# A change to a kernel

A Trainium2 kernel in raw Bass. Each change is traced through the code before it is run; then its result is given, and at the end why.

## The inputs

From the reference program:

~~~python
kernel_name = 'mk_seq_postln_d1_jaxref_r4_fa6ba5'
~~~

The reference program's inputs, by name, type and shape:

~~~text
L0_attn_x: float32 [8, 512, 512]
L0_attn_wq: float32 [512, 2048]
L0_attn_wk: float32 [512, 512]
L0_attn_wv: float32 [512, 512]
L0_attn_wo: float32 [2048, 512]
L0_ffn_gate_w: float32 [8, 512]
L0_ffn_W: float32 [512, 512]
L0_ffn_atoms: float32 [64, 4096]
L0_ffn_expert_atom_weights: float32 [8, 64]
L0_ffn_importance: float32 [8, 4096]
L0_ffn_mask_idx: int32 [4096]
~~~

## The kernel

This version passes the check below. Parts that the changes do not touch are left out, as marked.

~~~python
from contextlib import ExitStack
import concourse.bass as bass
from concourse import mybir
F32 = mybir.dt.float32
F32R = mybir.dt.float32r
BF16 = mybir.dt.bfloat16
I32 = mybir.dt.int32
U32 = mybir.dt.uint32
ALU = mybir.AluOpType
ACT = mybir.ActivationFunctionType
AX = mybir.AxisListType
P = 128
NB, T, DM = 8, 512, 512
# ... lines 14 to 18 left out
NE, NA, NS = 8, 64, 4096
NJ = NS // P
QUAD = 4
NT = NB * TT
# ... lines 23 to 25 left out
CAP = NB * T
ETILES = CAP // P
TILES = (2 * CAP + NE * (P - 1)) // P
GROUP = 4
TURNS = -(-TILES // GROUP)
JT = GROUP * TURNS
P_SHIFT = P.bit_length() - 1
PLACE_SHIFT = (NE * ETILES).bit_length() - 1
SHIFT = DM.bit_length() - 1
# ... lines 35 to 42 left out
class Routing:
    def __init__(self, sb, sem, psum, r_dram, x1_dram, table):
        self.psum, self.r_dram, self.x1_dram, self.table = psum, r_dram, x1_dram, table
# ... lines 46 to 56 left out
        self.number = sb("route_number", [P, NE])
        self.expert = sb("route_expert", [P, 2])
        self.rank = sb("route_rank", [P, 2])
# ... lines 60 to 62 left out
        self.rank_i = sb("route_rank_i", [P, 2], I32)
        self.tile_i = sb("route_tile_i", [P, 2], I32)
# ... lines 65 to 76 stand in the diff
        self.s_var = sem("route_var")
        self.s_rstd_ready = sem("route_rstd_ready")
# ... lines 79 to 86 left out
        self.s_placed = sem("route_placed")
        self.s_token_copied = sem("route_token_copied")
    def place_early(self, sb):
        self.gate = sb("route_gate", [P, NE, DM])
        self.rows = sb("route_rows", [P, DM])
        self.product = sb("route_product", [P, 2, DM])
class First:
    def __init__(self, sb, sem):
        self.x_in = sb("x_in", [P, TT, DM])
# ... lines 96 to 98 left out
        self.wo_raw = sb("wo_raw", [P, G, DM])
# ... lines 100 to 107 left out
def build(nc, x, wq, wk, wv, wo, gate_w, w_ffn, atoms, eaw, importance, mask_idx, out):
    r_dram = nc.dram_tensor("attn_residual", (NT - TT, P, DM), F32, kind="Internal").ap()
    d_dram = nc.dram_tensor("expert_weights", (DM * DM + P, NE), F32, kind="Internal").ap()
# ... lines 111 to 119 stand in the diff
    wo_v = wo.rearrange("(h p) n -> p h n", p=P)
    with ExitStack() as top:
        def sem(name):
            return top.enter_context(nc.semaphore(name))
        ident = top.enter_context(nc.sbuf_tensor("ident", [P, P], F32))
        lower = top.enter_context(nc.sbuf_tensor("lower", [P, P], F32))
        upper = top.enter_context(nc.sbuf_tensor("upper", [P, P], F32))
        ones = top.enter_context(nc.sbuf_tensor("ones", [P, P], F32))
        psum = top.enter_context(nc.psum_tensor("psum", [P, 8, 512], F32))
        causal = top.enter_context(nc.sbuf_tensor("causal", [P, T], F32))
        row_i = top.enter_context(nc.sbuf_tensor("row_i", [P, NJ], I32))
        entry_sum = top.enter_context(nc.sbuf_tensor("entry_sum", [P, NJ, NE], F32))
        s_passed = sem("waits_passed")
        def sb(name, shape, dt=F32):
            return top.enter_context(nc.sbuf_tensor(name, shape, dt))
        R = Routing(sb, sem, psum, r_dram, x1_dram, table)
        y_acc = top.enter_context(nc.sbuf_tensor("y_acc", [P, TT, DM], F32))
        with ExitStack() as early:
            def early_sb(name, shape, dt=F32):
                return early.enter_context(nc.sbuf_tensor(name, shape, dt))
            F = First(early_sb, sem)
            R.place_early(early_sb)
            expert_entries(nc, sem, psum, ident, causal, lower, upper, ones, R, F, row_i, entry_sum, d_dram,
                           x_rows, wq_v, wk_v, wv_v, gate_w, w_ffn, atoms, eaw, importance, mask_idx)
            attention(nc, sem, s_passed, psum, ident, causal, upper, ones, R, F, row_i, entry_sum, y_acc, x_rows,
                      r_store, d_dram, wq_v, wk_v, wo_v)
        experts(nc, sem, s_passed, psum, ident, upper, ones, R, y_acc, gate_w, d_dram, y_dram)
        combine(nc, sem, s_passed, R, y_dram, out_rows)
def route_load(sp, R, tt, row):
    wait_apart(sp, R.s_x1_out, 16 * (tt + 1), R.passed)
    wait_apart(sp, R.s_ranks_read, tt + 1, R.passed)
    sp.dma_start(R.rows[:], row).then_inc(R.s_rows_in, 16)
def route_store(sp, R, tt, row):
    wait_apart(sp, R.s_x1_ready, tt + 1, R.passed)
    sp.dma_start(row, R.rows[:]).then_inc(R.s_x1_out, 16)
def route_rstd(pool, R, tt):
    wait_apart(pool, R.s_var, tt + 1, R.passed)
# ... lines 157 to 165 stand in the diff
                                in_=R.slot[:, k], in_offset=None).then_inc(R.s_placed, 16)
def route_exp(act, R, tt):
# ... lines 168 to 175 left out
def route_step(dve, R, tt, k, ins):
    ins.then_inc(R.s_chain, 1)
    wait_apart(dve, R.s_chain, tt * CHAIN + k, R.passed)
def route_variance(dve, R, tt):
# ... lines 180 to 182 left out
    dve.tensor_scalar(R.var_eps[:], R.mean_var[:, 1:2], EPS, None, ALU.add).then_inc(R.s_var, 1)
def route_normalize(dve, R, tt):
    dve.wait_ge(R.s_rstd_ready, tt + 1)
    dve.tensor_scalar(R.rows[:], R.rows[:], R.mean_var[:, 0:1], R.rstd[:], ALU.subtract, ALU.mult).then_inc(R.s_x1_ready, 1)
    dve.wait_ge(R.s_x1_ready, tt + 1)
def route_logits(dve, R, tt, experts):
    for e in experts:
        dve.tensor_tensor_reduce(R.product[:, e % 2], R.rows[:], R.gate[:, e], 1.0, 0.0, ALU.mult, ALU.add,
                                 R.logits[:, e:e + 1]).then_inc(R.s_chain, 1)
        if e:
            wait_apart(dve, R.s_chain, tt * CHAIN + 2 + e, R.passed)
def route_best(dve, R, tt):
    step = lambda k, ins: route_step(dve, R, tt, k, ins)
    wait_apart(dve, R.s_chain, tt * CHAIN + 10, R.passed)
# ... lines 197 to 200 left out
    step(14, dve.tensor_copy(R.expert[:], R.best_at[:, 0:2]))
def route_chosen(dve, R, tt):
    step = lambda k, ins: route_step(dve, R, tt, k, ins)
    for k in range(2):
        last = dve.tensor_scalar(R.chosen[:, k], R.number[:], R.expert[:, k:k + 1], None, ALU.is_equal)
    step(15, last)
# ... lines 207 to 213 stand in the diff
    dve.wait_ge(R.s_placed, 32 * (tt + 1))
    dve.tensor_copy(R.slot[:, 0, 1:2].bitcast(F32), R.share_sum[:])
    dve.tensor_tensor(R.slot[:, 1, 1:2].bitcast(F32), R.share_sum[:], R.gap[:, 1:2], ALU.mult)
def route_ranked(dve, R, tt, bank):
# ... lines 218 to 220 left out
    wait_apart(dve, R.s_ranks_read, tt + 2, R.passed)
    step(18, dve.tensor_tensor(R.counts[:], R.counts[:], R.chosen[:, 2], ALU.add))
    for k in range(2):
        step(19 + k, dve.tensor_tensor_reduce(R.product8[:, k], R.ranks[:], R.chosen[:, k], 1.0, 0.0, ALU.mult, ALU.add,
                                              R.rank[:, k:k + 1]))
    step(21, dve.tensor_copy(R.rank_i[:], R.rank[:]))
def route_places(dve, R, tt):
    step = lambda k, ins: route_step(dve, R, tt, k, ins)
    step(22, dve.tensor_scalar(R.tile_i[:], R.rank_i[:], P_SHIFT, None, ALU.logical_shift_right))
# ... lines 230 to 236 stand in the diff
    src = wk_v[:, :, bass.ds(g * HD, HD)] if j == 0 else wq_v[:, :, bass.ds((g * G + j - 1) * HD, HD)]
    sp.dma_start(F.w_raw[:, j], src).then_inc(F.s_w_in[j], 16)
def split_slot(pool, F, j, k, passed):
    pool_round(pool, F.w_hi[:, j], F.w_raw[:, j]).then_inc(F.s_pool_step, 1)
    wait_apart(pool, F.s_pool_step, k + 1, passed)
# ... lines 242 to 259 left out
def expert_entries(nc, sem, psum, ident, causal, lower, upper, ones, R, F, row_i, entry_sum, d_dram, x_rows,
                   wq_v, wk_v, wv_v, gate_w, w_ffn, atoms, eaw, importance, mask_idx):
    with ExitStack() as ctx:
        def sb(name, shape, dt=F32):
            return ctx.enter_context(nc.sbuf_tensor(name, shape, dt))
        idx_i, idx_r_i, idx_c_i = sb("idx_i", [P, NJ], I32), sb("idx_r_i", [P, NJ], I32), sb("idx_c_i", [P, NJ], I32)
        idx_f, row_f, dup, gap_f = sb("idx_f", [P, NJ]), sb("row_f", [P, NJ]), sb("dup", [P, NJ]), sb("gap_f", [P, NJ])
# ... lines 267 to 273 stand in the diff
        atoms_sb, imp_sb = sb("atoms_sb", [NA, NS]), sb("imp_sb", [NE, NS])
        w_sb, wT = sb("w_sb", [P, TT, DM]), sb("wT", [P, C, DM])
        fill_sb = sb("fill_sb", [P, 2, DM * NE])
# ... lines 277 to 290 left out
        def _(sp):
# ... lines 292 to 298 left out
            for c in range(C):
                sp.wait_ge(s_fill, c + 1)
                sp.dma_start(d_dram[c * P * DM:(c + 1) * P * DM, :].rearrange("(p r) e -> p (r e)", p=P),
# ... lines 302 to 305 left out
        def _(pool):
            pool.dma_start(idx_i[:], mask_idx.rearrange("(p j) -> p j", p=P)).then_inc(s_idx_in, 16)
            pool.dma_start(eaw_sb[:], eaw).then_inc(s_eaw_in, 16)
            pool.dma_start(R.gate[:].rearrange("p e d -> p (e d)"),
                           gate_w.rearrange("e d -> (e d)").unsqueeze(0).broadcast_to([P, NE * DM])).then_inc(s_gate_in, 16)
            pool.memset(ident[:], 0.0).then_inc(s_const_step, 1)
            pool.memset(ones[:], 1.0)
# ... lines 313 to 319 stand in the diff
            pool.affine_select(out=ident[:], in_=ident[:], compare_op=ALU.not_equal, fill=1.0, base=0,
                               pattern=[[-1, P]], channel_multiplier=1).then_inc(s_const, 1)
            pool.affine_select(out=causal[:, T - P:T], in_=causal[:, T - P:T], compare_op=ALU.is_ge, fill=MASKED, base=0,
                               pattern=[[-1, P]], channel_multiplier=1).then_inc(s_const, 1)
            pool.affine_select(out=lower[:], in_=lower[:], compare_op=ALU.is_gt, fill=0.0, base=0,
# ... lines 325 to 338 stand in the diff
                    pool.wait_ge(s_fill_out[c % 2], 16)
                pool_round(pool, fill_sb[:, c % 2].rearrange("p (r e) -> p r e", e=NE),
                                 wT[:, c, :].unsqueeze(2).broadcast_to([P, DM, NE])).then_inc(s_fill, 1)
                for j in {1: (0, 1, 2), 2: (3, 4)}.get(c, ()):
                    pool.wait_ge(F.s_w_in[j], 16)
                    split_slot(pool, F, j, j, R.passed)
            pool.wait_ge(s_gate_in, 16)
            pool.wait_ge(R.s_placed, 32)
# ... lines 347 to 399 left out
        def _(dve):
            chain = 0
            def after(ins):
                nonlocal chain
                chain += 1
                ins.then_inc(s_chain, 1)
                dve.wait_ge(s_chain, chain)
# ... lines 407 to 417 left out
            dve.tensor_scalar(eaw_e[:], eaw_e[:], small[:, 2:3], None, ALU.mult).then_inc(s_mix, 1)
            after(dve.tensor_tensor(row_f[:], idx_r_i[:], idx_c_i[:], ALU.add))
            dve.wait_ge(s_const, 1)
            for c in range(C):
# ... lines 422 to 426 left out
                dve.tensor_tensor(wT[:, c, c * P:(c + 1) * P], psum[:, c, c * P:(c + 1) * P], ident[:], ALU.add).then_inc(s_wT, 1)
# ... lines 428 to 431 left out
            dve.tensor_scalar(gap_f[:], row_f[:], -1.0, spare_f[:, 0:1], ALU.mult, ALU.add).then_inc(s_gap, 1)
            flat = entry[:].rearrange("p j e -> p (j e)")
# ... lines 434 to 438 left out
            dve.tensor_tensor(flat, psum[:, 6, 0:NJ * NE], flat, ALU.mult).then_inc(s_entry, 1)
# ... lines 440 to 442 left out
            for q in range(NJ // QUAD):
# ... lines 444 to 446 left out
                dve.tensor_tensor(same[:, q % 2], psum[:, (5, 7)[q % 2], :].rearrange("p (j n) -> p j n", n=P),
                                  idx_f[:, QUAD * q:QUAD * (q + 1)].unsqueeze(2).broadcast_to([P, QUAD, P]),
                                  ALU.is_equal).then_inc(s_same, 1)
# ... lines 450 to 452 left out
                dve.tensor_tensor(same_lower[:, q % 2], same[:, q % 2], lower[:].unsqueeze(1).broadcast_to([P, QUAD, P]),
                                  ALU.mult).then_inc(s_same_lower, 1)
# ... lines 455 to 464 left out
def wait_apart(eng, semaphore, count, passed):
    eng.wait_ge(semaphore, count)
    eng.sem_inc(passed, 1)
# ... lines 468 to 480 left out
def attention(nc, sem, s_passed, psum, ident, causal, upper, ones, R, F, row_i, entry_sum, y_acc, x_rows, r_store,
              d_dram, wq_v, wk_v, wo_v):
    with ExitStack() as ctx:
        def sb(name, shape, dt=F32):
            return ctx.enter_context(nc.sbuf_tensor(name, shape, dt))
# ... lines 486 to 500 left out
        row_now = sb("row_now", [P, 1], I32)
# ... lines 502 to 508 left out
        s_norm = sem("probs_normalized")
# ... lines 510 to 518 left out
        s_y, s_y_acc = sem("y_tiles_ready"), sem("y_tiles_added")
# ... lines 520 to 522 left out
        def _(sp):
# ... lines 524 to 535 left out
            def iteration(b, g, it, kind, route):
                if route:
                    wait_apart(sp, s_r_out, 16 * b, s_passed)
# ... lines 539 to 552 left out
                if kind == "batch":
                    wait_apart(sp, s_y_acc, TT + (it + 1) * TT, s_passed)
                    sp.dma_start(r_store[bass.ds(b, 1)].rearrange("a p t d -> (a p) t d"), y_acc[:]).then_inc(s_r_out, 16)
                    wait_apart(sp, s_seed, b + 2, s_passed)
                    wait_apart(sp, s_xt, (b + 2) * C, s_passed)
                    sp.dma_start(x_in[:], x_rows[bass.ds(next_batch(b), 1)].rearrange("a p t d -> (a p) t d")).then_inc(s_x_in, 16)
# ... lines 559 to 563 left out
            sp.wait_ge(R.s_x1_out, 16 * (NT - TT + 1))
        @block.gpsimd
        def _(pool):
            def split_v(g, k):
                src = v_raw[:, :, bass.ds(g * HD, HD)]
                pool.tensor_copy(v_hi[:], src).then_inc(s_pool_step, 1)
                wait_apart(pool, s_pool_step, k + 1, s_passed)
                pool.tensor_tensor(v_lo[:], src, v_hi[:].bitcast(F32), ALU.subtract).then_inc(s_vg, 1)
            def split_wo(h, it, k):
                wait_apart(pool, s_wo_in[h], 16 * (it + 1), s_passed)
                pool_round(pool, wo_hi[:, h], wo_raw[:, h]).then_inc(s_pool_step, 1)
                wait_apart(pool, s_pool_step, k + 1, s_passed)
                pool.tensor_tensor(wo_lo[:, h], wo_raw[:, h], wo_hi[:, h].bitcast(F32), ALU.subtract).then_inc(s_wo, 1)
            def normalize(n, buf):
                wait_apart(pool, s_inv, n + 1, s_passed)
                for i in range(TT):
                    a = ROW_AT[i]
                    p = probs[:, buf, a:a + (i + 1) * P]
                    last = pool.tensor_scalar(p, p, row_inv[:, buf, i:i + 1], 1.0, ALU.mult, ALU.mult)
                last.then_inc(s_norm, 1)
            def slot(it_next, j, k):
                wait_apart(pool, s_w_in[j], 16 * (it_next + 1), s_passed)
                if j == 0:
                    wait_apart(pool, s_k, it_next, s_passed)
                else:
                    wait_apart(pool, s_q, (it_next - 1) * G + j, s_passed)
# ... lines 590 to 597 left out
            def iteration(b, g, it, kind, route):
# ... lines 599 to 623 left out
                wait_apart(pool, s_scatter, 16 * (it + 1), s_passed)
                pool.tensor_copy(row_now[:], row_i[:, bass.ds(it, 1)]).then_inc(s_entry, 1)
                pool.tensor_copy(entry_now[:], entry_sum[:, bass.ds(it, 1), :].rearrange("p a e -> p (a e)")).then_inc(s_entry, 1)
                wait_apart(pool, s_entry, 2 * it + 2, s_passed)
                pool.indirect_dma_start(out=d_dram, out_offset=bass.IndirectOffsetOnAxis(ap=row_now[:, 0:1], axis=0),
                                        in_=entry_now[:], in_offset=None, compute_op=ALU.add).then_inc(s_scatter, 16)
# ... lines 630 to 633 left out
                if kind == "group":
                    wait_apart(pool, s_o, n0 + G, s_passed)
# ... lines 636 to 642 left out
                if kind == "batch":
                    wait_apart(pool, s_x_in, 16 * (b + 2), s_passed)
                    wait_apart(pool, s_r_out, 16 * (b + 1), s_passed)
                    pool_round(pool, y_acc[:], x_in[:]).then_inc(s_seed, 1)
                    wait_apart(pool, s_v_raw, (b + 2) * TT, s_passed)
                    split_v(0, k0 + k)
            pool.dma_start(d_dram[DM * DM:DM * DM + P, :], entry_sum[:, 0, :]).then_inc(s_scatter, 16)
            run(pool, iteration)
            pool.wait_ge(s_scatter, 16 * (NIT + 1))
            pool.wait_ge(R.s_placed, 32 * (NT - TT + 1))
        @block.tensor
        def _(pe):
# ... lines 655 to 669 left out
            def transposes(n, buf, units):
                if 0 in units:
                    pe.wait_ge(s_norm, n + 1)
# ... lines 673 to 725 left out
            def out_rows(t, it):
# ... lines 727 to 734 left out
                last.then_inc(s_y, 1)
# ... lines 736 to 790 left out
        def _(act):
# ... lines 792 to 813 left out
            def qT(n, buf):
                act.wait_ge(s_q, n + 1)
                act.mul(qT_hi[:, buf], psum[:, BANK_A, :], SCALE).then_inc(s_q_hi, 1)
# ... lines 817 to 864 left out
        def _(dve):
            def maxima(n, buf):
                for i, bank, col in ROWS:
                    if i != 0:
                        wait_apart(dve, s_qk, 3 * n + bank + 1, s_passed)
# ... lines 870 to 875 left out
            def inverse(n, buf):
                dve.wait_ge(s_exp, 3 * n + 3)
                dve.reciprocal(row_inv[:, buf], row_sum[:, buf]).then_inc(s_inv, 1)
# ... lines 879 to 893 left out
            def qT(n, buf):
                dve.wait_ge(s_q_hi, n + 1)
                dve.scalar_tensor_tensor(out=qT_lo[:, buf], in0=psum[:, BANK_A, :], scalar=SCALE,
                                         in1=qT_hi[:, buf].bitcast(F32), op0=ALU.mult, op1=ALU.subtract).then_inc(s_q_lo, 1)
# ... lines 898 to 903 left out
            def add_rows(it, t):
                dve.wait_ge(s_y, it * TT + t + 1)
                dve.tensor_tensor(y_acc[:, t], psum[:, (BANK_C, BANK_B)[t % 2], :], y_acc[:, t], ALU.add).then_inc(s_y_acc, 1)
# ... lines 907 to 912 left out
            def iteration(b, g, it, kind, route):
# ... lines 914 to 954 left out
                if kind != "end":
# ... lines 956 to 958 left out
                if kind != "end":
# ... lines 960 to 968 left out
                if kind != "end":
# ... lines 970 to 975 left out
def experts(nc, sem, s_passed, psum, ident, upper, ones, R, rows, gate_w, d_dram, y_dram):
    LAST = NT - TT
    with ExitStack() as ctx:
        def sb(name, shape, dt=F32):
            return ctx.enter_context(nc.sbuf_tensor(name, shape, dt))
        d_hi, d_lo = sb("d_hi", [P, C, NE, DM], F32R), sb("d_lo", [P, C, NE, DM], F32R)
        STAGES = 3
# ... lines 983 to 989 stand in the diff
        ends, starts = sb("ends", [P, NE]), sb("starts", [P, NE])
# ... lines 991 to 997 stand in the diff
        rstd, halves = sb("last_rstd", [P, TT]), sb("minus_halves", [P, TT])
        clipped, best = sb("last_clipped", [P, TT, NE]), sb("last_best", [P, TT, 8])
        best_at, gap, share_sum = sb("last_best_at", [P, TT, 8], U32), sb("last_gap", [P, 2, TT]), sb("last_share_sum", [P, TT])
        expert, chosen = sb("last_expert", [P, TT, 2]), sb("last_chosen", [P, 3, TT, NE])
        before = sb("chosen_before", [P, TT + 1, NE])
        ranks, rank, product8 = sb("last_ranks", [P, TT, NE]), sb("last_rank", [P, TT, 2]), sb("last_product8", [P, TT, 2, NE])
        rank_i, tile_i, place_i = sb("last_rank_i", [P, TT, 2], I32), sb("last_tile_i", [P, TT, 2], I32), sb("last_place_i", [P, TT, 2], I32)
        tile_f, place_tile = sb("last_tile_f", [P, TT, 2]), sb("last_place_tile", [P, TT, 2], I32)
        s_d_in = [sem(f"d_stage_{k}_loaded") for k in range(STAGES)]
        s_d_hi, s_d_lo, s_d_lo_pool = sem("d_hi_ready"), sem("d_lo_ready"), sem("d_lo_pool_ready")
# ... lines 1008 to 1014 stand in the diff
        s_y_out = [sem(f"expert_rows_{k}_stored") for k in range(GROUP)]
        s_gate_in, s_var, s_rstd, s_x1, s_x1_out = (sem("gate_rows_loaded"), sem("last_variances_ready"),
# ... lines 1017 to 1027 left out
        def place(w, q, e):
            return w[:, q // 2, e, (q % 2) * (DM // 2):(q % 2 + 1) * (DM // 2)]
        @block.sync
        def _(sp):
            sp.dma_start(gate_rows[:], gate_w).then_inc(s_gate_in, 16)
            weights = d_dram[0:DM * DM, :].rearrange("(c p h r) e -> c h p (r e)", c=C, p=P, h=2)
            for q in range(PARTS):
# ... lines 1035 to 1037 left out
                sp.dma_start(stage[:, q % STAGES], weights[q // 2, q % 2]).then_inc(s_d_in[q % STAGES], 16)
                if q == 3:
                    sp.wait_ge(s_x1, TT)
# ... lines 1041 to 1052 stand in the diff
            pool.memset(halves[:], -0.5).then_inc(s_halves, 1)
            pool.wait_ge(s_halves, 1)
            pool.wait_ge(s_var, 1)
            pool.tensor_tensor(rstd[:], var_eps[:], halves[:], ALU.pow).then_inc(s_rstd, 1)
            for q in range(PARTS):
# ... lines 1058 to 1061 left out
                if q == PARTS // 2 - 1:
                    pool.wait_ge(s_place, 1)
                    for t in range(TT):
                        for k in range(2):
# ... lines 1066 to 1085 stand in the diff
            for c in range(C):
                last = pe.transpose(psum[:, 1, c * NE:(c + 1) * NE], gate_rows[:, c * P:(c + 1) * P], ident[0:NE, 0:NE])
# ... lines 1088 to 1110 left out
            def turn(j, k, loaded):
                pe.wait_ge(s_tok_in[k], loaded)
                for c in range(C):
                    last = pe.transpose(psum[:, 2 + k % 2, c * P:(c + 1) * P], token_rows[:, k, c * P:(c + 1) * P], ident[:])
                last.then_inc(s_turn, 1)
            def multiply(j, k):
# ... lines 1117 to 1119 left out
                for c in range(C):
                    hi = d_hi[:, c, bass.ds(e, 1), :].rearrange("p a n -> p (a n)")
                    lo = d_lo[:, c, bass.ds(e, 1), :].rearrange("p a n -> p (a n)")
# ... lines 1123 to 1125 left out
                last.then_inc(s_y, 1)
            def turn_of_loop(i, more):
                for k in range(GROUP):
                    j = i * GROUP + k
                    if k < GROUP - 1:
                        turn(j + 1, k + 1, 16 * (i + 1))
                    elif more:
                        turn(j + 1, 0, 16 * (i + 2))
                    multiply(j, k)
            turn(0, 0, 16)
            with pe.Fori(0, TURNS - 1) as i:
                turn_of_loop(i, True)
            turn_of_loop(TURNS - 1, False)
        @block.scalar
        def _(act):
# ... lines 1141 to 1149 left out
                    act.wait_ge(s_gap, 1)
                    act.activation(gap[:, 1], gap[:, 0], ACT.Exp).then_inc(s_gap_exp, 1)
# ... lines 1152 to 1170 stand in the diff
            def after(ins):
                nonlocal steps
# ... lines 1173 to 1181 stand in the diff
            for t in range(TT):
                last = dve.bn_aggr(mean_var[:, t], stats[:, t])
            after(last)
            dve.tensor_scalar(var_eps[:], mean_var[:, :, 1], EPS, None, ALU.add).then_inc(s_var, 1)
            dve.wait_ge(s_rstd, 1)
            for t in range(TT):
                dve.tensor_scalar(rows[:, t], rows[:, t], mean_var[:, t, 0:1], rstd[:, t:t + 1], ALU.subtract,
                                  ALU.mult).then_inc(s_x1, 1)
# ... lines 1190 to 1211 left out
            after(dve.tensor_copy(expert[:], best_at[:, :, 0:2]))
            for t in range(TT):
                for k in range(2):
                    last = dve.tensor_scalar(chosen[:, k, t], R.number[:], expert[:, t, k:k + 1], None, ALU.is_equal)
            after(last)
            after(dve.tensor_tensor(chosen[:, 2], chosen[:, 0], chosen[:, 1], ALU.add))
            after(dve.tensor_copy(before[:, 0], R.counts[:]))
# ... lines 1219 to 1226 stand in the diff
            after(dve.tensor_scalar(share_sum[:], gap[:, 1], 1.0, None, ALU.add))
            after(dve.reciprocal(share_sum[:], share_sum[:]))
# ... lines 1229 to 1235 stand in the diff
                for k in range(2):
                    last = dve.tensor_tensor_reduce(product8[:, t, k], ranks[:, t], chosen[:, k, t], 1.0, 0.0, ALU.mult,
                                                    ALU.add, rank[:, t, k:k + 1])
            after(last)
            after(dve.tensor_copy(rank_i[:], rank[:]))
            dve.tensor_scalar(tile_i[:], rank_i[:], P_SHIFT, None, ALU.logical_shift_right)
            after(dve.tensor_scalar(place_i[:], rank_i[:], P - 1, PLACE_SHIFT, ALU.bitwise_and, ALU.logical_shift_left))
# ... lines 1243 to 1250 stand in the diff
            after(dve.tensor_scalar(counts_i[:], psum[:, 1, 0:NE], float(P - 1), None, ALU.add))
            after(dve.tensor_scalar(tiles_i[:], counts_i[:], P_SHIFT, None, ALU.logical_shift_right))
            after(dve.tensor_copy(tiles[:], tiles_i[:]))
            after(dve.tensor_copy(ends[:, 0:1], tiles[:, 0:1]))
            for e in range(1, NE):
                after(dve.tensor_tensor(ends[:, e:e + 1], ends[:, e - 1:e], tiles[:, e:e + 1], ALU.add))
# ... lines 1257 to 1259 left out
            after(dve.tensor_copy(tile_at[:], tile_at_i[:]))
            after(dve.tensor_tensor(behind[:], tile_at[:].unsqueeze(1).broadcast_to([P, NE, JT]),
                                    ends[:].unsqueeze(2).broadcast_to([P, NE, JT]), ALU.is_ge))
            dve.tensor_tensor(behind_tiles[:], behind[:], tiles[:].unsqueeze(2).broadcast_to([P, NE, JT]),
                              ALU.mult).then_inc(s_behind, 1)
            after(dve.tensor_reduce(tile_expert[:], behind[:].rearrange("p e j -> p j e"), AX.X, ALU.add))
            dve.wait_ge(s_behind, 1)
            after(dve.tensor_reduce(tile_start[:], behind_tiles[:].rearrange("p e j -> p j e"), AX.X, ALU.add))
            lows(6)
            after(dve.tensor_scalar(tile_expert[:], tile_expert[:], float(NE - 1), None, ALU.min))
            after(dve.tensor_tensor(tile_step[:], tile_at[:], tile_start[:], ALU.subtract))
            after(dve.tensor_scalar(tile_step[:], tile_step[:], float(ETILES - 1), None, ALU.min))
            after(dve.scalar_tensor_tensor(out=tile_number_i[:], in0=tile_expert[:], scalar=float(ETILES),
                                           in1=tile_step[:], op0=ALU.mult, op1=ALU.add))
# ... lines 1274 to 1279 stand in the diff
                dve.tensor_copy(share_now[:, k:k + 1], slots[:, bass.ds(number, 1), 1].bitcast(F32)).then_inc(s_share_now, 1)
                dve.tensor_tensor(xT_lo[:, k % 2].rearrange("p c n -> p (c n)"), psum[:, 2 + k % 2, :],
                                  xT_hi[:, k % 2].rearrange("p c n -> p (c n)").bitcast(F32), ALU.subtract).then_inc(s_lo, 1)
# ... lines 1283 to 1295 stand in the diff
    OUTER = PAIRS // BUF
    with ExitStack() as ctx:
        def sb(name, shape, dt=F32):
# ... lines 1299 to 1369 stand in the diff
                for t in range(2):
                    wait_apart(dve, s_used, 2 * (BUF + u) + t + 1, s_passed)
                    dve.bn_stats(stats[:, k % 2, t], z[:, k, t]).then_inc(s_step, 1)
                for t in range(2):
                    wait_apart(dve, s_step, STEPS * u + 1 + t, s_passed)
                    dve.bn_aggr(mean_var[:, k, t], stats[:, k % 2, t]).then_inc(s_step, 1)
                wait_apart(dve, s_step, STEPS * u + 4, s_passed)
                dve.tensor_scalar(var_eps[:, k], mean_var[:, k, :, 1], EPS, None, ALU.add).then_inc(s_var, 1)
            def shift_of(u, k):
                dve.wait_ge(s_rstd, u + 1)
                for t in range(2):
                    dve.scalar_tensor_tensor(out=shift[:, k, t:t + 1], in0=mean_var[:, k, t, 0:1], scalar=-1.0,
# ... lines 1382 to 1389 stand in the diff
                    u = i * BUF + k
                    if k < BUF - 1:
                        total(u + 1, k + 1, i)
                    elif more:
                        total(u + 1, 0, i + 1)
                    shift_of(u, k)
            with dve.Fori(0, OUTER - 1) as i:
                pairs(i, True)
            pairs(OUTER - 1, False)
_INS = ['L0_attn_x', 'L0_attn_wq', 'L0_attn_wk', 'L0_attn_wv', 'L0_attn_wo', 'L0_ffn_gate_w', 'L0_ffn_W',
        'L0_ffn_atoms', 'L0_ffn_expert_atom_weights', 'L0_ffn_importance', 'L0_ffn_mask_idx']
_OUTS = [((NB, T, DM), 'float32')]
def kernel(**inputs):
# ... lines 1403 to 1408 left out
    for name in _INS:
        a = _np.ascontiguousarray(inputs[name])
        arrays[f"in_{name}_dram"] = a
        args.append(nc.dram_tensor(f"in_{name}_dram", a.shape, _mybir.dt.from_np(a.dtype), kind="ExternalInput").ap())
    for i, (shape, dtype) in enumerate(_OUTS):
        dt = _mybir.dt.from_np(_np.dtype(dtype))
        args.append(nc.dram_tensor(f"out_{i}_dram", shape, dt, kind="ExternalOutput").ap())
# ... lines 1416 to 1419 left out
~~~

## The check

Each version is built for the chip and then run in the instruction-level simulator with its race detector on. The run must end, and the outputs must be finite and agree with the reference within bounds. A version can fail by a data race, a semaphore race, a deadlock, NaN or inf, wrong values, a read of memory that it has not written, or a refusal by the build. The simulator fills memory that was never written with NaN and refuses most reads of bytes that still belong to an earlier tile. The race detector takes semaphore waits and drains, with what follows from them, as order. Queue order serves between TensorE's matmuls and transposes, except in the row-tile case below; on another engine it does not order a compute instruction's write after an earlier compute instruction's read, whatever the distance. It also counts as data races, when nothing orders them, two engines on one PSUM bank and 32-partition quadrant, reads included; two matmuls from different row tiles of one tiling mode into one bank and quadrant; and two Pool instructions in which different Q7 cores both read or both write the same 16 partitions, the cores being counted from each operand's start partition. A wait on an engine's compute instruction covers its earlier compute instructions. Most reads of SBUF or PSUM bytes last written under another tensor's name are refused, padding included.

## Change 1, to the kernel above

~~~diff
--- before.py
+++ after.py
@@ -65,12 +65,9 @@
         self.place_i = sb("route_place_i", [P, 2], I32)
         self.tile_f = sb("route_tile_f", [P, 2])
         self.place_tile = sb("route_place_tile", [P, 2], I32)
-        self.tokens = sb("route_tokens", [P, NT], I32)
+        self.tokens = sb("route_tokens", [P, 2, NT], I32)
         self.slot = sb("route_slot", [P, 2, 2], I32)
         self.share_sum = sb("route_share_sum", [P, 1])
-        self.row_i = sb("route_row_i", [P, 2 * NT], I32)
-        self.experts = sb("route_experts", [P, 2, NT])
-        self.all_ranks = sb("route_all_ranks", [P, 2, NT])
         self.passed = sem("route_waits_passed")
         self.s_rows_in = sem("route_rows_in")
         self.s_chain = sem("route_chain")
@@ -111,9 +108,9 @@
     x_rows = x.rearrange("b (t p) d -> b p t d", p=P)
     x1_dram = nc.dram_tensor("x1", (NT * P, DM), F32, kind="Internal").ap()
     table = nc.dram_tensor("expert_slots", (NE * CAP, 2), I32, kind="Internal").ap()
-    y_dram = nc.dram_tensor("expert_rows", (JT * P, DM), F32, kind="Internal").ap()
+    y_dram = nc.dram_tensor("chosen_rows", (2 * CAP + P, DM), F32, kind="Internal").ap()
     r_store = r_dram.rearrange("(b t) p d -> b p t d", t=TT)
-    out_rows = out.rearrange("b (t p) d -> (b t) p d", p=P)
+    out_rows = out.rearrange("b t d -> (b t) d")
     wq_v = wq.rearrange("(c p) n -> p c n", p=P)
     wk_v = wk.rearrange("(c p) n -> p c n", p=P)
     wv_v = wv.rearrange("(c p) n -> p c n", p=P)
@@ -157,9 +154,8 @@
     pool.tensor_tensor(R.rstd[:], R.var_eps[:], R.minus_half[:], ALU.pow).then_inc(R.s_rstd_ready, 1)
 def route_place(pool, R, tt):
     wait_apart(pool, R.s_placed, 32 * (tt + 1), R.passed)
-    for k in range(2):
-        pool.tensor_copy(R.slot[:, k, 0:1], R.tokens[:, bass.ds(tt, 1)]).then_inc(R.s_token_copied, 1)
-    wait_apart(pool, R.s_token_copied, 2 * tt + 2, R.passed)
+    pool.tensor_copy(R.slot[:, :, 0:1], R.tokens[:, :, bass.ds(tt, 1)]).then_inc(R.s_token_copied, 1)
+    wait_apart(pool, R.s_token_copied, tt + 1, R.passed)
     wait_apart(pool, R.s_place_ready, tt + 1, R.passed)
     for k in range(2):
         pool.indirect_dma_start(out=R.table, out_offset=bass.IndirectOffsetOnAxis(ap=R.place_tile[:, k:k + 1], axis=0),
@@ -207,7 +203,6 @@
     dve.tensor_tensor(R.chosen[:, 2], R.chosen[:, 0], R.chosen[:, 1], ALU.add).then_inc(R.s_chosen_ready, 1)
 def route_shares(dve, R, tt):
     step = lambda k, ins: route_step(dve, R, tt, k, ins)
-    dve.tensor_copy(R.experts[:, :, bass.ds(tt, 1)].rearrange("p k a -> p (k a)"), R.expert[:])
     dve.wait_ge(R.s_gap_exp, tt + 1)
     step(16, dve.tensor_scalar(R.share_sum[:], R.gap[:, 1:2], 1.0, None, ALU.add))
     step(17, dve.reciprocal(R.share_sum[:], R.share_sum[:]))
@@ -230,7 +225,6 @@
     step(23, dve.tensor_scalar(R.place_i[:], R.rank_i[:], P - 1, PLACE_SHIFT, ALU.bitwise_and, ALU.logical_shift_left))
     step(24, dve.scalar_tensor_tensor(out=R.tile_f[:], in0=R.expert[:], scalar=float(ETILES), in1=R.tile_i[:],
                                       op0=ALU.mult, op1=ALU.add))
-    dve.tensor_copy(R.all_ranks[:, :, bass.ds(tt, 1)].rearrange("p k a -> p (k a)"), R.rank[:])
     dve.wait_ge(R.s_placed, 32 * (tt + 1))
     dve.tensor_tensor(R.place_tile[:], R.tile_f[:], R.place_i[:], ALU.add).then_inc(R.s_place_ready, 1)
 def load_slot(sp, F, wq_v, wk_v, j, g):
@@ -267,7 +261,7 @@
         spare_i, spare_f = sb("spare_i", [P, 1], I32), sb("spare_f", [P, 1])
         entry = sb("entry", [P, NJ, NE])
         same, same_lower = sb("same", [P, 2, QUAD, P]), sb("same_lower", [P, 2, QUAD, P])
-        zeros_i = sb("zeros_i", [P, 2 * NE * ETILES], I32)
+        empty_i = sb("empty_slots", [P, NE * ETILES, 2], I32)
         number_i = sb("number_i", [P, NE], I32)
         small = sb("small", [NE, 4])
         eaw_sb, eaw_e, eawT = sb("eaw_sb", [NE, NA]), sb("eaw_e", [NE, NA]), sb("eawT", [NA, NE])
@@ -313,7 +307,7 @@
             pool.memset(upper[:], 1.0)
             pool.memset(R.minus_half[:], -0.5)
             pool.memset(R.counts[:], 0.0)
-            pool.memset(zeros_i[:], 0)
+            pool.memset(empty_i[:, :, 1:2], 0)
             pool.memset(causal[:], 0.0).then_inc(s_const_step, 1)
             pool.memset(lower[:], 1.0).then_inc(s_const_step, 1)
             pool.wait_ge(s_const_step, 3)
@@ -325,14 +319,15 @@
                                pattern=[[-1, P]], channel_multiplier=1).then_inc(s_const, 1)
             pool.affine_select(out=upper[:], in_=upper[:], compare_op=ALU.is_gt, fill=0.0, base=0,
                                pattern=[[1, P]], channel_multiplier=-1)
-            pool.iota(R.tokens[:], pattern=[[P, NT]], base=0, channel_multiplier=1)
+            pool.iota(R.tokens[:], pattern=[[CAP, 2], [P, NT]], base=0, channel_multiplier=1)
+            pool.iota(empty_i[:, :, 0:1], pattern=[[0, NE * ETILES], [0, 1]], base=2 * CAP, channel_multiplier=1)
             pool.iota(number_i[:], pattern=[[1, NE]], base=0, channel_multiplier=0)
             pool.iota(spare_i[:], pattern=[[0, 1]], base=DM * DM, channel_multiplier=1).then_inc(s_const, 1)
             pool.wait_ge(s_const, 4)
             pool.tensor_copy(R.number[:], number_i[:])
             halves = R.table.rearrange("(h p n) a -> h p (n a)", h=2, p=P // 2)
             for half in range(2):
-                pool.dma_start(halves[half], zeros_i[0:P // 2]).then_inc(R.s_placed, 16)
+                pool.dma_start(halves[half], empty_i[half * P // 2:(half + 1) * P // 2].rearrange("p n a -> p (n a)")).then_inc(R.s_placed, 16)
             for c in range(C):
                 pool.wait_ge(s_wT, c + 1)
                 if c >= 2:
@@ -983,7 +978,8 @@
         stage = sb("stage", [P, STAGES, DM * NE // 2])
         token_rows, y_rows = stage[:, 0].rearrange("p (k d) -> p k d", d=DM), stage[:, 1].rearrange("p (k d) -> p k d", d=DM)
         xT_hi, xT_lo = sb("tokT_hi", [P, 2, C, P], F32R), sb("tokT_lo", [P, 2, C, P], F32R)
-        slots, ids_now = sb("slots", [P, NE * ETILES, 2], I32), sb("ids_now", [P, GROUP], I32)
+        slots, token_ids = sb("slots", [P, NE * ETILES, 2], I32), sb("token_ids", [P, NE * ETILES], I32)
+        ids_now, dest_now = sb("ids_now", [P, GROUP], I32), sb("dest_now", [P, 2, GROUP], I32)
         share_now, last_slot = sb("share_now", [P, GROUP]), sb("last_slot", [P, TT, 2, 2], I32)
         tile_at_i, tile_at = sb("tile_at_i", [P, JT], I32), sb("tile_at", [P, JT])
         counts_i, tiles_i, tiles = sb("counts_i", [P, NE], I32), sb("tiles_i", [P, NE], I32), sb("tiles", [P, NE])
@@ -991,7 +987,6 @@
         tile_expert, tile_start, tile_step = sb("tile_expert", [P, JT]), sb("tile_start", [P, JT]), sb("tile_step", [P, JT])
         tile_expert_i, tile_number_i = sb("tile_expert_i", [P, JT], I32), sb("tile_number_i", [P, JT], I32)
         behind, behind_tiles = sb("behind", [P, NE, JT]), sb("behind_tiles", [P, NE, JT])
-        row, row_step = sb("row", [P, 2 * NT]), sb("row_step", [P, 2 * NT])
         gate_rows, gateT = sb("gate_rows", [NE, DM]), sb("gateT", [P, C, NE])
         x1T, logitsT = sb("x1T", [P, C, TT * P]), sb("logitsT", [NE, TT * P])
         stats, mean_var, var_eps = sb("last_stats", [P, TT, 6]), sb("last_mean_var", [P, TT, 2]), sb("last_var_eps", [P, TT])
@@ -1008,7 +1003,7 @@
         s_ids_in, s_tile_at, s_counts, s_tiles = (sem("token_ids_loaded"), sem("tile_numbers_ready"),
                                                   sem("expert_counts_ready"), sem("expert_tiles_ready"))
         s_step, s_behind = sem("dve_step_experts"), sem("behind_ready")
-        s_ids_now, s_share_now = sem("ids_copied"), sem("shares_copied")
+        s_ids, s_ids_now, s_share_now = sem("token_ids_ready"), sem("ids_copied"), sem("shares_copied")
         s_tok_in = [sem(f"token_rows_{k}_loaded") for k in range(GROUP)]
         s_turn, s_hi, s_lo = sem("tokens_turned"), sem("tokT_hi_ready"), sem("tokT_lo_ready")
         s_y, s_y_sb = sem("expert_rows_ready"), sem("expert_rows_copied")
@@ -1041,12 +1036,8 @@
                     sp.dma_start(R.x1_dram[LAST * P:, :].rearrange("(t p) d -> p t d", p=P), rows[:]).then_inc(s_x1_out, 16)
             sp.wait_ge(R.s_placed, 32 * (NT + 1))
             sp.dma_start(slots[:].rearrange("p n a -> p (n a)"), R.table.rearrange("(p n) a -> p (n a)", p=P)).then_inc(s_ids_in, 16)
-            with sp.Fori(0, TURNS) as i:
-                for k in range(GROUP):
-                    wait_apart(sp, s_y_sb, i * GROUP + k + 1, s_passed)
-                    sp.dma_start(y_dram[bass.ds((i * GROUP + k) * P, P), :], y_rows[:, k]).then_inc(s_y_out[k], 16)
             for k in range(GROUP):
-                sp.wait_ge(s_y_out[k], 16 * (TURNS + 1))
+                sp.wait_ge(s_y_out[k], 16 * TURNS)
         @block.gpsimd
         def _(pool):
             pool.iota(tile_at_i[:], pattern=[[1, JT]], base=0, channel_multiplier=0).then_inc(s_tile_at, 1)
@@ -1066,20 +1057,38 @@
                             pool.indirect_dma_start(
                                 out=R.table, out_offset=bass.IndirectOffsetOnAxis(ap=place_tile[:, t, k:k + 1], axis=0),
                                 in_=last_slot[:, t, k], in_offset=None).then_inc(R.s_placed, 16)
-            pool.wait_ge(s_ids_in, 16)
+            pool.wait_ge(s_ids, 1)
             pool.wait_ge(s_x1_out, 16)
             pool.wait_ge(s_d_lo, sum(DVE_E))
             pool.wait_ge(s_tiles, 1)
-            with pool.Fori(0, TURNS) as i:
+            def fetch(j, k, buf):
+                number = pool.value_load(tile_number_i[0:1, bass.ds(j, 1)], min_val=0, max_val=NE * ETILES - 1)
+                wait_apart(pool, s_turn, j + 1, s_passed)
+                pool.tensor_copy(ids_now[:, k:k + 1], token_ids[:, bass.ds(number, 1)]).then_inc(s_ids_now, 1)
+                pool.tensor_copy(dest_now[:, buf, k:k + 1], slots[:, bass.ds(number, 1), 0]).then_inc(s_ids_now, 1)
+                wait_apart(pool, s_ids_now, 2 * j + 2, s_passed)
+                pool.indirect_dma_start(out=token_rows[:, k], out_offset=None, in_=R.x1_dram,
+                                        in_offset=bass.IndirectOffsetOnAxis(ap=ids_now[:, k:k + 1], axis=0)
+                                        ).then_inc(s_tok_in[k], 16)
+            def send(j, k, buf):
+                wait_apart(pool, s_y_sb, j + 1, s_passed)
+                pool.indirect_dma_start(out=y_dram, out_offset=bass.IndirectOffsetOnAxis(ap=dest_now[:, buf, k:k + 1], axis=0),
+                                        in_=y_rows[:, k], in_offset=None).then_inc(s_y_out[k], 16)
+            def turn_of_loop(i, buf, more):
                 for k in range(GROUP):
-                    j = i * GROUP + k
-                    number = pool.value_load(tile_number_i[0:1, bass.ds(j, 1)], min_val=0, max_val=NE * ETILES - 1)
-                    wait_apart(pool, s_turn, j + 1, s_passed)
-                    pool.tensor_copy(ids_now[:, k:k + 1], slots[:, bass.ds(number, 1), 0]).then_inc(s_ids_now, 1)
-                    wait_apart(pool, s_ids_now, j + 1, s_passed)
-                    pool.indirect_dma_start(out=token_rows[:, k], out_offset=None, in_=R.x1_dram,
-                                            in_offset=bass.IndirectOffsetOnAxis(ap=ids_now[:, k:k + 1], axis=0)
-                                            ).then_inc(s_tok_in[k], 16)
+                    if more:
+                        fetch((i + 1) * GROUP + k, k, 1 - buf)
+                    if k:
+                        send(i * GROUP + k - 1, k - 1, buf)
+                send(i * GROUP + GROUP - 1, GROUP - 1, buf)
+            for k in range(GROUP):
+                fetch(k, k, 0)
+            with pool.Fori(0, (TURNS - 1) // 2) as i:
+                turn_of_loop(i * 2, 0, True)
+                turn_of_loop(i * 2 + 1, 1, True)
+            if TURNS % 2 == 0:
+                turn_of_loop(TURNS - 2, 0, True)
+            turn_of_loop(TURNS - 1, (TURNS - 1) % 2, False)
         @block.tensor
         def _(pe):
             pe.wait_ge(s_gate_in, 16)
@@ -1152,19 +1161,21 @@
             def high(j, k):
                 act.wait_ge(s_turn, GROUP + j + 1)
                 act.copy(xT_hi[:, k % 2].rearrange("p c n -> p (c n)"), psum[:, 2 + k % 2, :]).then_inc(s_hi, 1)
-            def turn_of_loop(i, more):
+            def turn_of_loop(i, first, more):
                 for k in range(GROUP):
                     j = i * GROUP + k
                     if k < GROUP - 1 or more:
                         high(j + 1, (k + 1) % GROUP)
                     act.wait_ge(s_y, j + 1)
-                    act.wait_ge(s_y_out[k], 16 * (i + 1))
+                    if not first:
+                        act.wait_ge(s_y_out[k], 16 * i)
                     act.wait_ge(s_share_now, j + 1)
                     act.activation(y_rows[:, k], psum[:, 4 + k, :], ACT.Copy, scale=share_now[:, k:k + 1]).then_inc(s_y_sb, 1)
             high(0, 0)
-            with act.Fori(0, TURNS - 1) as i:
-                turn_of_loop(i, True)
-            turn_of_loop(TURNS - 1, False)
+            turn_of_loop(0, True, True)
+            with act.Fori(1, TURNS - 1) as i:
+                turn_of_loop(i, False, True)
+            turn_of_loop(TURNS - 1, False, False)
         @block.vector
         def _(dve):
             steps = 0
@@ -1173,9 +1184,7 @@
                 steps += 1
                 ins.then_inc(s_step, 1)
                 dve.wait_ge(s_step, steps)
-            for k in range(GROUP):
-                dve.memset(row[:, k:k + 1], 0.0).then_inc(s_y_out[k], 16)
-            dve.memset(row_step[:], 0.0).then_inc(s_turn, GROUP)
+            dve.memset(tile_at[:], 0.0).then_inc(s_turn, GROUP)
             for t in range(TT):
                 last = dve.bn_stats(stats[:, t], rows[:, t])
             after(last)
@@ -1219,8 +1228,6 @@
             for t in range(TT):
                 after(dve.tensor_tensor(before[:, t + 1], before[:, t], chosen[:, 2, t], ALU.add))
             dve.tensor_copy(share_sum[:], gap[:, 0]).then_inc(s_chosen, 2)
-            for k in range(2):
-                dve.tensor_copy(R.experts[:, k, LAST:NT], expert[:, :, k])
             lows(2)
             dve.wait_ge(s_gap_exp, 1)
             dve.wait_ge(s_chosen, 2)
@@ -1229,7 +1236,7 @@
             dve.tensor_copy(last_slot[:, :, 0, 1].bitcast(F32), share_sum[:])
             dve.tensor_tensor(last_slot[:, :, 1, 1].bitcast(F32), share_sum[:], gap[:, 1], ALU.mult)
             for k in range(2):
-                dve.tensor_copy(last_slot[:, :, k, 0], R.tokens[:, LAST:NT])
+                dve.tensor_copy(last_slot[:, :, k, 0], R.tokens[:, k, LAST:NT])
             dve.wait_ge(s_ranked, 1)
             after(dve.tensor_copy(ranks[:].rearrange("p t e -> p (t e)"), psum[:, 0, 0:TT * NE]))
             for t in range(TT):
@@ -1243,8 +1250,6 @@
             after(dve.scalar_tensor_tensor(out=tile_f[:], in0=expert[:], scalar=float(ETILES), in1=tile_i[:],
                                            op0=ALU.mult, op1=ALU.add))
             dve.tensor_tensor(place_tile[:], tile_f[:], place_i[:], ALU.add).then_inc(s_place, 1)
-            for k in range(2):
-                dve.tensor_copy(R.all_ranks[:, k, LAST:NT], rank[:, :, k])
             lows(3)
             lows(4)
             dve.wait_ge(s_counts, 1)
@@ -1274,6 +1279,7 @@
             dve.tensor_copy(tile_expert_i[:], tile_expert[:]).then_inc(s_tiles, 1)
             lows(7)
             dve.wait_ge(s_ids_in, 16)
+            dve.tensor_scalar(token_ids[:], slots[:, :, 0], CAP - 1, None, ALU.bitwise_and).then_inc(s_ids, 1)
             def low(j, k):
                 number = dve.value_load(tile_number_i[0:1, bass.ds(j, 1)], min_val=0, max_val=NE * ETILES - 1)
                 dve.wait_ge(s_hi, j + 1)
@@ -1283,13 +1289,6 @@
             with dve.Fori(0, TURNS) as i:
                 for k in range(GROUP):
                     low(i * GROUP + k, k)
-            flat = R.experts[:].rearrange("p k t -> p (k t)")
-            after(dve.tensor_scalar(starts[:], starts[:], float(P), None, ALU.mult))
-            after(dve.tensor_copy(row[:], R.all_ranks[:].rearrange("p k t -> p (k t)")))
-            for e in range(NE):
-                after(dve.tensor_scalar(row_step[:], flat, float(e), starts[:, e:e + 1], ALU.is_equal, ALU.mult))
-                after(dve.tensor_tensor(row[:], row[:], row_step[:], ALU.add))
-            after(dve.tensor_copy(R.row_i[:], row[:]))
 def combine(nc, sem, s_passed, R, y_dram, out_rows):
     BUF = 4
     PAIRS = NT // 2
@@ -1299,71 +1298,67 @@
             return ctx.enter_context(nc.sbuf_tensor(name, shape, dt))
         y0, y1 = sb("c_y0", [P, BUF, 2, DM]), sb("c_y1", [P, BUF, 2, DM])
         z, y_out = sb("c_z", [P, BUF, 2, DM]), sb("c_out", [P, BUF, 2, DM])
-        row_now = sb("c_row_now", [P, BUF, 2, 2], I32)
         stats, mean_var, var_eps = sb("c_stats", [P, 2, 2, 6]), sb("c_mean_var", [P, BUF, 2, 2]), sb("c_var_eps", [P, BUF, 2])
         rstd, shift = sb("c_rstd", [P, BUF, 2]), sb("c_shift", [P, BUF, 2])
         halves = sb("c_minus_half", [P, 2])
         s_y = [sem(f"c_rows_{k}_loaded") for k in range(BUF)]
-        s_row_now, s_used = sem("c_row_copied"), sem("c_rows_used")
+        s_used = sem("c_rows_used")
         s_step, s_var, s_rstd, s_shift, s_norm = (sem("c_step"), sem("c_var_ready"), sem("c_rstd_ready"),
                                                   sem("c_shift_ready"), sem("c_normalized"))
         s_out = [sem(f"c_out_{k}_stored") for k in range(BUF)]
         s_halves = sem("c_minus_half_ready")
         block = ctx.enter_context(nc.Block())
-        out_pairs = out_rows.rearrange("(u t) p d -> u p t d", t=2)
+        out_pairs = out_rows.rearrange("(u s) d -> u s d", s=2 * P).rearrange("u (p t) d -> u p t d", t=2)
+        y_pairs = y_dram[0:2 * CAP, :].rearrange("(c u p t) d -> c u p t d", c=2, p=P, t=2)
         @block.sync
         def _(sp):
-            def store(u, k):
-                wait_apart(sp, s_norm, 2 * (BUF + u) + 2, s_passed)
-                sp.dma_start(out_pairs[bass.ds(u, 1)].rearrange("a p t d -> (a p) t d"), y_out[:, k]).then_inc(s_out[k], 16)
+            def load(u, k):
+                wait_apart(sp, s_used, 2 * u + 2, s_passed)
+                for c, y in enumerate((y0, y1)):
+                    sp.dma_start(y[:, k], y_pairs[c, bass.ds(u, 1)].rearrange("a p t d -> (a p) t d")).then_inc(s_y[k], 16)
             with sp.Fori(0, OUTER) as i:
                 for k in range(BUF):
-                    store(i * BUF + k, k)
+                    load(i * BUF + k, k)
             for k in range(BUF):
-                sp.wait_ge(s_out[k], 16 * (OUTER + 1))
+                sp.wait_ge(s_out[k], 16 * OUTER)
         @block.gpsimd
         def _(pool):
-            def gather(u, k):
-                wait_apart(pool, s_used, 2 * u + 2, s_passed)
-                for c in range(2):
-                    pool.tensor_copy(row_now[:, k, c], R.row_i[:, bass.ds(c * NT + u * 2, 2)]).then_inc(s_row_now, 1)
-                wait_apart(pool, s_row_now, 2 * u + 2, s_passed)
-                for t in range(2):
-                    for c, y in enumerate((y0, y1)):
-                        pool.indirect_dma_start(out=y[:, k, t], out_offset=None, in_=y_dram,
-                                                in_offset=bass.IndirectOffsetOnAxis(ap=row_now[:, k, c, t:t + 1], axis=0)
-                                                ).then_inc(s_y[k], 16)
+            def store(u, k):
+                wait_apart(pool, s_norm, 2 * (BUF + u) + 2, s_passed)
+                pool.dma_start(out_pairs[bass.ds(u, 1)].rearrange("a p t d -> (a p) t d"), y_out[:, k]).then_inc(s_out[k], 16)
             def rstd_of(u, k):
                 wait_apart(pool, s_var, u + 1, s_passed)
                 pool.tensor_tensor(rstd[:, k], var_eps[:, k], halves[:], ALU.pow).then_inc(s_rstd, 1)
             def pairs(i, more):
                 for k in range(BUF):
-                    if k < BUF - 3 or more:
-                        gather(i * BUF + k + 3, (k + 3) % BUF)
-                    rstd_of(i * BUF + k, k)
+                    if k < BUF - 1 or more:
+                        rstd_of(i * BUF + k + 1, (k + 1) % BUF)
+                    store(i * BUF + k, k)
             pool.memset(halves[:], -0.5).then_inc(s_halves, 1)
             pool.wait_ge(s_halves, 1)
-            for k in range(3):
-                gather(k, k)
+            rstd_of(0, 0)
             with pool.Fori(0, OUTER - 1) as i:
                 pairs(i, True)
             pairs(OUTER - 1, False)
         @block.scalar
         def _(act):
-            def normalize(u, k, i):
+            def normalize(u, k, i, first):
                 act.wait_ge(s_shift, 2 * u + 2)
-                act.wait_ge(s_out[k], 16 * (i + 1))
+                if not first:
+                    act.wait_ge(s_out[k], 16 * i)
                 for t in range(2):
                     act.activation(y_out[:, k, t], z[:, k, t], ACT.Identity, bias=shift[:, k, t:t + 1],
                                    scale=rstd[:, k, t:t + 1]).then_inc(s_norm, 1)
-            with act.Fori(0, OUTER) as i:
+            for k in range(BUF):
+                normalize(k, k, 0, True)
+            with act.Fori(1, OUTER) as i:
                 for k in range(BUF):
-                    normalize(i * BUF + k, k, i)
+                    normalize(i * BUF + k, k, i, False)
         @block.vector
         def _(dve):
             STEPS = 4
             def total(u, k, i):
-                wait_apart(dve, s_y[k], 64 * (i + 1), s_passed)
+                wait_apart(dve, s_y[k], 32 * (i + 1), s_passed)
                 wait_apart(dve, s_norm, 2 * u + 2, s_passed)
                 for t in range(2):
                     dve.tensor_tensor(z[:, k, t], y0[:, k, t], y1[:, k, t], ALU.add).then_inc(s_used, 1)
@@ -1382,8 +1377,6 @@
                                              in1=rstd[:, k, t:t + 1], op0=ALU.mult, op1=ALU.mult).then_inc(s_shift, 1)
             dve.memset(stats[:], 0.0).then_inc(s_used, 2 * BUF)
             dve.memset(shift[:], 0.0).then_inc(s_norm, 2 * BUF)
-            for k in range(BUF):
-                dve.memset(y_out[:, k, 0, 0:1], 0.0).then_inc(s_out[k], 16)
             total(0, 0, 0)
             def pairs(i, more):
                 for k in range(BUF):
~~~

### Trace

1. Diff, in order.
   - Routing: `tokens` becomes [P, 2, NT]; `row_i`, `experts` and `all_ranks` go.
   - DRAM: `y_dram` becomes 2*CAP + P = 8320 rows; `out_rows` becomes flat.
   - `route_place`: one copy for both k, `s_token_copied` at tt + 1.
   - Table prefill: `empty_i` replaces `zeros_i`, with a new iota.
   - `experts`: `token_ids`, `dest_now`, `s_ids`; the SP stores become Pool scatters; Pool gains `fetch`/`send`; ACT peels turn 0; DVE loses the row computation.
   - `combine`: Pool gathers become SP loads, stores move to Pool, `s_y` counts 32 per trip, and the `s_out` seeds go.

2. Constants. NB*T = 4096 = CAP, NT = 32, ETILES = 32. TILES = 9208 // 128 = 71, TURNS = 18, JT = 72. PAIRS = 16, OUTER = 4.

3. Are the slot ids right? The iota gives k*4096 + 128*tt + p. Empty slots hold 8192 + p in word 0 and 0 in word 1. The place is (rank & 127) << 8 plus 32*e + tile, so table row p*256 + n lands on `slots` partition p. The prefill halves use partitions 0-63 and 64-127 of `empty_i`, which match table rows by p. `CAP - 1` turns 8192 + p into token p and k*4096 + t into t. The largest destination is 8319 < 8320. Ids stay below 2^24, so the copies are exact. Closed.

4. Is the prefill ordered? The memset and iota of `empty_i` precede the `spare_i` iota that increments `s_const`, and `pool.wait_ge(s_const, 4)` covers them before the DMAs. `pool.wait_ge(R.s_placed, 32)` holds their completion. In `route_place` the single copy gives tt + 1 increments, which matches its wait. It writes only word 0, while DVE writes word 1.

5. Space. The top level drops 768 bytes and gains 128. `experts` gains 1024 + 32 and drops 512. The net is negative.

6. DVE start. `tile_at` is memset with `s_turn` += 4, then rewritten after many `after` waits. Pool's fetch j waits for j + 1, so fetches 0-3 run on the seed; PE cannot increment before a fetch. `s_ids` follows `dve.wait_ge(s_ids_in, 16)`, so Pool's reads of both `token_ids` and `slots` are covered.

7. Pool turns. `Fori(0, 8)` handles turns 0-15 with buffers 0 and 1; turn 16 uses buffer 0 and turn 17 buffer 1. Turn 16 fetches 68-71, the last index of JT. Each `s_y_out[k]` gets 18*16 = 288, the final SP wait. ACT at turn i waits for 16*i, the i earlier sends of that k.

8. Can it deadlock? fetch(4) needs PE turn 0; fetch(5) turn 1; send(0) needs multiply(0), which follows turn(1), already fetched. send(3) needs multiply(3), after turn(4), whose fetch(4) was issued. Middle and last turns repeat this. No cycle shows in the printed lines.

9. Do scatters hit the same row of `y_dram`? Padding rows 8192 + p are distinct within a tile but repeat between experts' last tiles. send(j+4) waits on `s_y_sb`, whose ACT write waited for send(j), so tiles four apart are ordered. Only experts of three tiles or fewer would bring two padded tiles closer. Tiles past the real total N get expert 7 and step j - N, repeating its first tiles with the same values, a distance of expert 7's tile count. With roughly 1024 entries per expert that is about eight. Counts are not printed, so this stays a small risk.

10. Is `dest_now` reused safely? Turn i reads `dest_now[:, buf, k:k + 1]` in send(j), j = 4i + k. Turn i + 1 has the other `buf` and its fetch(j+8) writes `1 - buf`, the same column. Before that copy Pool waits for `s_turn` at j + 9, meaning PE turns through j + 4.

11. Does turn(j+4) show that send(j) finished? Only ACT's wait before y(j+4) and the final SP wait look at `s_y_out`. y(j+4) needs multiply(j+4), which PE issues after turn(j+4) and turn(j+5). `turn` is printed whole and waits only for `s_tok_in`. Pool's own last `s_y_sb` wait is from send(j+2), or send(j+3) when k = 0, giving at most y(j+3). With j = 0: fetch(8) has `s_turn` ≥ 9 and `s_y_sb` ≥ 4, while send(0) is awaited first by ACT y(4). No hidden line can supply it, since y(4) is later than turn(4) on every schedule.

12. Could Pool's own order close it? Later Pool copies with `s_ids_now` waits cover Pool instructions, but `send` is a DMA whose completion is `s_y_out`. The Trainium skill's DMA page states the completion semaphore as the ordering an author has. It also says Q7 cores generate SWDGE descriptors, so the offset list may be consumed at generation; if the detector counts the offset read there, the later `s_ids_now` waits would order it. If it belongs to the DMA, the write of `dest_now` in fetch(8) races with send(0). The other offset lists in this kernel are rewritten only after the DMA's semaphore: `row_now` after `s_scatter`, `R.place_tile` after `s_placed`, and `ids_now` after `s_turn`, which follows `s_tok_in`.

13. `combine`. `y_pairs` and `out_pairs` both map u*256 + 2p + t, so rows agree. load(4) waits for `s_used` 10: seed 8 plus pair 0's two. Two DMAs give 32 per trip and DVE waits for the full 32. store(u) waits for 8 + 2u + 2. Normalizing trip i waits for 16*i stores; the totals are 64 = 16*OUTER. rstd(u+1) precedes store(u), while DVE's total(u+1) needs only loads and earlier norms, so the queues advance. Every row 0..8191 is written, since each token has two slots.

14. Weighing. Addresses, counts and queue order hold. The exposed access is the rewrite of `dest_now` by fetch(j+8) without any wait on send(j)'s `s_y_out`, present on every schedule if the offset read belongs to the DMA. Padding-row overlap is less likely. The forecast is a data race, with a real chance that the offset read counts as done at issue.

Verdict before the run: it fails with a data race (chance of passing: 46 in 100).

### Result

The version failed with a data race.

~~~text
RaceCondition: Single-core race (core 0)
WRITE(dest_now) without proper synchronization with prior op READ(dest_now) that updates expert_rows_0_stored to 16, but this WRITE only waited on expert_rows_0_stored >= 0.
Prior Instruction I-6953 :  PL DMACopy out=[dt.float32@chosen_rows_set:[[512, 8320], [1, 512]]] in=[dt.float32@stage_set+2048:[[6144, 128], [1, 512]], dt.int32@dest_now_set:[[8, 128], [1, 1]], R[Pool_last_index_6951]] queue=qPoolDynamic mode=Copy oob_is_err=True cce_op=AluOpType.bypass single_packet=False ant_dge_precooked=False  update:S[expert_rows_0_stored]+=16
Current Instruction I-7077 :  PL TensorCopy out=[dt.int32@dest_now_set:[[8, 128], [1, 1]]] in=[dt.int32@slots_set:R[Pool_tmp_7082][[512, 128], [2, 1]]]  update:S[ids_copied]++1
~~~

## Trying a fix

Steps 10 to 12 found it: `fetch(8)`'s `TensorCopy` rewrites `dest_now[:, 0, 0:1]`, which `send(0)` reads until `expert_rows_0_stored`, that is `s_y_out[0]`, reaches 16. In turn `i`, Pool must first wait for `16 * i`.

~~~diff
--- before.py
+++ after.py
@@ -1078,4 +1078,5 @@
                 for k in range(GROUP):
                     if more:
+                        wait_apart(pool, s_y_out[k], 16 * i, s_passed)
                         fetch((i + 1) * GROUP + k, k, 1 - buf)
                     if k:
~~~

Before the fetch in turn `i`, Pool has issued exactly `i` sends for this `k`, so `16 * i` is their full count and the next increment follows the wait. Turn 0 waits for 0, and `fetch(8)` waits for 16. The awaited DMAs are already issued, so no deadlock arises. The risks left are repeated padding rows of `y_dram`, the register count of the new wait, and a fault hidden in `combine`. Chance of passing: 84 in 100.

The patched version passed the check.

The pass confirms the cause. The patch cures the fault: by the fetches of turn `i`, `16 * i` is the full count of the sends issued for slot `k`, the last being the former user of that `dest_now` column. The wait stands before the whole fetch, so it also holds back the `ids_now` copy and the token gather, which do not need it. `combine` needed no second mend here. The patched version was not run on a chip.

## Why change 1 failed

The rule, from the message: a scatter's read of its offset list lasts until the scatter's completion semaphore has risen. The original kernel had no `dest_now`; SP stored `y_rows` to rows computed from the loop counter, so that store had no offset list that could be rewritten. The Trainium skill's page on DMA names the completion semaphore as the order. Whether a chip would be harmed is open, since these runs do not show when the list is read.

The trace in hindsight. One side claim is too narrow: step 9 says only experts of three tiles or fewer bring padded tiles closer than four, but an expert 7 of four to six tiles can too, when the tiles past N run beyond its own tiles into all-empty ones. This did not bear on the verdict.

Step 11 decided it, with the reused column from step 10. The result settles step 12's open question for the check: the offset read counts as the DMA's, so the `s_ids_now` waits do not cover it.

Step 9's overlap on padding rows rests on a guessed count of about 1024 entries per expert. The patched version keeps the same scatter and met no race with the check's inputs; neither experts with three tiles or fewer nor the expert 7 case above were shown to run.

To carry over. When the offset list of an indirect DMA is reused, double-buffered or not, check that the engine rewriting a slot has waited, directly or through another engine, on the completion semaphore of the last DMA that read it; progress of a different stage may fall just short.
